# A change to a kernel

A Trainium2 kernel in Tile for eight cores. Each change is traced through the code before it is run; then its result is given, and at the end why.

## The inputs

From the reference program:

~~~python
kernel_name = 'mk_xattn_ffn_d1_seqx_r8_f5a9f1'
~~~

The reference program's inputs, by name, type and shape, before any split over the cores:

~~~text
x: bfloat16 [16, 256, 128]
ctx_1024: bfloat16 [16, 64, 128]
L0_xattn_Wk: bfloat16 [128, 128]
L0_xattn_Wv: bfloat16 [128, 128]
L0_xattn_bv: bfloat16 [128]
L0_xattn_Wq: bfloat16 [128, 128]
L0_xattn_bq: bfloat16 [128]
L0_xattn_Wo: bfloat16 [128, 128]
L0_xattn_bo: bfloat16 [128]
L0_ffn_Wr: bfloat16 [128, 8]
L0_ffn_br: bfloat16 [8]
L0_ffn_W1: bfloat16 [8, 128, 512]
L0_ffn_b1: bfloat16 [8, 512]
L0_ffn_g1: bfloat16 [8, 512]
L0_ffn_be1: bfloat16 [8, 512]
L0_ffn_W2: bfloat16 [8, 512, 128]
L0_ffn_b2: bfloat16 [8, 128]
L0_ffn_g2: bfloat16 [8, 128]
L0_ffn_be2: bfloat16 [8, 128]
~~~

## The kernel

This version passes the check below.

~~~python
import ml_dtypes
import numpy as np
from concourse import mybir
from concourse.libnrt import (
    PhysicalAddress,
    get_dma_mask_from_physical,
    logical_to_physical_core_id,
)
BF = mybir.dt.bfloat16
F16 = mybir.dt.float16
F32 = mybir.dt.float32
U32 = mybir.dt.uint32
AF = mybir.ActivationFunctionType
ALU = mybir.AluOpType
AX = mybir.AxisListType
ET = mybir.EngineType
EPS = 1e-5
CHIP = ("core_a", "core_b", "hbm")
def input_shard_spec():
    return {"x": (CHIP, None, None), "ctx_1024": (CHIP, None, None)}
def _route(arm, src_rank, dst_rank):
    base = arm.logical - arm.logical % 8
    s = logical_to_physical_core_id(base + src_rank, arm.node_id_4, trn_type="TRN2")
    d = logical_to_physical_core_id(base + dst_rank, arm.node_id_4, trn_type="TRN2")
    return PhysicalAddress.from_phys(d, node_id=arm.node_id_4), get_dma_mask_from_physical(s, d)
def kernel(tc, ins, outs):
    nc = tc.nc
    pe, act, dve, pool, sp = nc.tensor, nc.scalar, nc.vector, nc.gpsimd, nc.sync
    W = {k: ins["L0_ffn_" + k] for k in ("Wr", "br", "W1", "b1", "g1", "be1", "W2", "b2", "g2", "be2")}
    A = {k: ins["L0_xattn_" + k] for k in ("Wk", "Wv", "bv", "Wq", "bq", "Wo", "bo")}
    blob = np.zeros((128, 128 * 3 + 12 + 512), np.float32)
    eye = np.eye(128, dtype=np.float32)
    blob[:, 0:128] = eye
    blob[:, 128:256] = eye
    blob[127, 128:256] = -1.0
    blob[:, 255] = 0.0
    blob[0, 256 + 127] = 1.0
    for j in range(4):
        blob[j, 384 + j] = 1.0
        blob[j, 388 + j] = -1.0
        blob[4 + j, 388 + j] = 1.0
        blob[j, 396 + 128 * j:524 + 128 * j] = 1.0
    cdram = nc.inline_tensor(blob.astype(ml_dtypes.bfloat16), name="consts_bf")
    sb_cm = tc.sbuf_pool(name="sb", bufs=1)
    wk_cm = tc.sbuf_pool(name="wk", bufs=2)
    ps_cm = tc.psum_pool(name="ps", bufs=1)
    with sb_cm as sb, wk_cm as wk, ps_cm as ps:
        def T(shape, dt, name):
            return sb.tile(shape, dt, name=name)
        def PS(tag, shape, dt, name):
            return ps.tile(shape, dt, name=name, tag=tag, bufs={"z": 3, "h": 2, "a": 1, "s": 1, "m": 1}[tag])
        C = T([128, 908], BF, "C")
        IB = C[:, 0:128]
        X = T([128, 2, 2, 128], BF, "X")
        CTX = T([128, 128], BF, "CTX")
        WK, WQ, WV, WO = (T([128, 128], BF, n) for n in ("WK", "WQ", "WV", "WO"))
        W1 = T([128, 8, 512], BF, "W1")
        W2 = T([128, 8, 4, 128], BF, "W2")
        W1p = T([128, 8, 512], BF, "W1p")
        W2p = T([128, 8, 4, 128], BF, "W2p")
        GBR = T([16, 512], BF, "GBR")
        BQ = T([128, 2], BF, "BQ")
        BO = T([1, 128], BF, "BO")
        BR = T([1, 8], BF, "BR")
        WR = T([128, 8], BF, "WR")
        G2R = T([8, 128], BF, "G2R")
        FR = T([128, 2, 128], BF, "FR")
        B2R = T([8, 2, 128], BF, "B2R")
        ones = T([128, 128], BF, "ones")
        dve.memset(ones[:], 1.0)
        junk = T([128, 512], BF, "junk")
        dve.memset(junk[:], 0.0)
        IH = T([128, 128], F16, "IH")
        sp.dma_start(out=X[:], in_=ins["x"][:, :, :].rearrange("b (p a) d -> p b a d", a=2))
        act.dma_start(out=WQ[:], in_=A["Wq"][:, :])
        sp.dma_start(out=C[:, 0:396], in_=cdram[:, 0:396])
        act.dma_start(out=WK[:], in_=A["Wk"][:, :])
        act.preload_act_table_set("natural_log_exp_and_others")
        sp.dma_start(out=CTX[:], in_=ins["ctx_1024"][:, :, :].rearrange("b c d -> (b c) d"))
        sp.dma_start(out=WO[:], in_=A["Wo"][:, :])
        sp.dma_start(out=WV[:], in_=A["Wv"][:, :])
        pool.dma_start(out=BQ[:, 0:1], in_=A["bq"][:].rearrange("(p o) -> p o", o=1))
        pool.dma_start(out=BO[:], in_=A["bo"][:].rearrange("(o p) -> o p", o=1))
        pool.dma_start(out=BQ[:, 1:2], in_=A["bv"][:].rearrange("(p o) -> p o", o=1))
        pool.dma_start(out=GBR[0:8, :], in_=W["g1"][:, :])
        pool.dma_start(out=GBR[8:16, :], in_=W["be1"][:, :])
        pool.dma_start(out=W1p[127:128, :, :], in_=W["b1"][:, :].rearrange("(o e) f -> o e f", o=1))
        for e in range(0, 8, 2):
            sp.dma_start(out=W1[:, e:e + 2, :], in_=W["W1"][e:e + 2, :, :].rearrange("e d f -> d e f"))
            if e == 2:
                sp.dma_start(out=W2[:, 0:2], in_=W["W2"][0:2, :, :].rearrange("e (f c) d -> f e c d", c=4))
        for e in range(2, 8, 2):
            sp.dma_start(out=W2[:, e:e + 2], in_=W["W2"][e:e + 2, :, :].rearrange("e (f c) d -> f e c d", c=4))
        pool.dma_start(out=WR[:], in_=W["Wr"][:, :])
        pool.dma_start(out=BR[:], in_=W["br"][:].rearrange("(o p) -> o p", o=1))
        pool.memset(B2R[:], 0.0)
        pool.dma_start(out=C[:, 396:908], in_=cdram[:, 396:908])
        pool.memset(FR[:], 0.0)
        pool.dma_start(out=B2R[4:8], in_=W["b2"][:, :].rearrange("(g j) d -> j g d", g=2))
        pool.dma_start(out=G2R[:], in_=W["g2"][:, :])
        pool.dma_start(out=FR[4:8], in_=W["g2"][:, :].rearrange("(g j) d -> j g d", g=2))
        pool.dma_start(out=FR[8:12], in_=W["be2"][:, :].rearrange("(g j) d -> j g d", g=2))
        G2B = T([128, 2, 4, 128], BF, "G2B")
        FB = T([128, 2, 128], BF, "FB")
        pool.memset(G2B[:], 0.0)
        pool.memset(FB[:], 0.0)
        for j in range(4):
            sp.dma_start(out=G2B[4 + j:5 + j, :, j, :], in_=W["g2"][:, :].rearrange("(g j) d -> j g d", g=2)[j:j + 1])
        sp.dma_start(out=FB[8:12], in_=W["be2"][:, :].rearrange("(g j) d -> j g d", g=2))
        iota = T([128, 8], F32, "iota")
        pool.iota(iota[:], pattern=[[1, 8]], base=0, channel_multiplier=0, allow_small_or_imprecise_dtypes=True)
        eps1 = T([128, 1], F32, "eps1")
        dve.memset(eps1[:], EPS)
        one1 = T([128, 1], F32, "one1")
        dve.memset(one1[:], 1.0)
        xaT = T([128, 2, 256], F16, "xaT")
        dve.memset(xaT[:], 1.0)
        xnT = T([128, 4, 128], F16, "xnT")
        dve.memset(xnT[:], 1.0)
        VO = T([128, 2, 2, 128], F16, "VO")
        dve.memset(VO[:], 0.0)
        O512 = T([128, 32], BF, "O512")
        dve.memset(O512[:], 1.0 / 512)
        O128 = T([128, 32], BF, "O128")
        dve.memset(O128[:], 1.0 / 128)
        ONEH = T([1, 128], F16, "ONEH")
        dve.memset(ONEH[:], 1.0)
        jp = PS("z", [128, 512], F32, "jp")
        def warm(n, w=512, jp=jp):
            for _ in range(n):
                pe.matmul(jp[:, 0:w], lhsT=junk[:, 0:128], rhs=junk[:, 0:w], start=True, stop=True)
        XA = T([128, 4, 128], F16, "XA")
        XN = T([128, 4, 128], F16, "XN")
        st1 = T([128, 4, 6], F32, "st1")
        mv1 = T([128, 4, 2], F32, "mv1")
        lv1 = T([128, 4], F32, "lv1")
        rs1 = T([128, 4], F32, "rs1")
        P = T([128, 2, 2, 64], F16, "P")
        psm = T([128, 4], F32, "psm")
        nmx = T([128, 4], F32, "nmx")
        rinv = T([128, 4], F32, "rinv")
        PT = T([128, 2, 128], F16, "PT")
        X2 = T([128, 4, 128], F32, "X2")
        st2 = T([128, 4, 6], F32, "st2")
        mv2 = T([128, 4, 2], F32, "mv2")
        lv2s = T([128, 4], F32, "lv2s")
        rs2 = T([128, 4], F32, "rs2")
        def bn(b, src, st):
            for a in range(2):
                dve.bn_stats(st[:, 2 * b + a, :], src(2 * b + a))
        def ag(b, st, mv):
            for i in (2 * b, 2 * b + 1):
                dve.bn_aggr(mv[:, i, :], st[:, i, :])
        def rstd(b, mv, lv, rs):
            r = slice(2 * b, 2 * b + 2)
            act.activation(lv[:, r], mv[:, r, 1], AF.Ln, bias=eps1[:, 0:1])
            act.activation(rs[:, r], lv[:, r], AF.Exp, scale=-0.5)
        def norm(b, out, src, mv, rs):
            for i in (2 * b, 2 * b + 1):
                dve.tensor_scalar(out[:, i, :], src(i), mv[:, i, 0:1], rs[:, i:i + 1], op0=ALU.subtract, op1=ALU.mult)
        def turn(b, src, dst, tag="h"):
            tp = PS(tag, [128, 2, 128], F16, "tp")
            for a in range(2):
                pe.transpose(tp[:, a, :], src[:, 2 * b + a, :], IH[:])
            return lambda: act.copy(dst, tp[0:127, :, :])
        xs = lambda i: X[:, i // 2, i % 2, :]
        x2s = lambda i: X2[:, i, :]
        W1P = {}
        def prep_w1(e, tag="z"):
            w1_p = PS(tag, [128, 512], F32, "w1_p")
            pe.matmul(w1_p[:], lhsT=C[:, 128:256], rhs=W1[:, e, :], start=True, stop=True)
            return lambda eng=act.copy: eng(W1p[0:127, e, :], w1_p[0:127, :])
        GB = T([128, 8, 4, 2], BF, "GB")
        def prep_gb():
            gb_p = PS("m", [128, 4, 16], BF, "gb_p")
            for c in range(4):
                pe.transpose(gb_p[:, c, :], GBR[:, c::4], IB[0:16, 0:16])
            dve.tensor_copy(GB[:].rearrange("p e c s -> p c s e"), gb_p[:].rearrange("p c (s e) -> p c s e", s=2))
        def prep_w2(e):
            pool.tensor_tensor(W2p[:, e], W2[:, e], GB[:, e, :, 0:1].broadcast_to([128, 4, 128]), op=ALU.mult)
        CDB = T([128, 2, 4, 128], BF, "CDB")
        MSP = [T([128, 2, 128], BF, f"MSP{k}") for k in range(2)]
        MK = T([8, 4], F32, "MK")
        CDc = T([128, 2, 2, 4], BF, "CDc")
        def rows_a():
            cd_p = PS("a", [128, 2, 4, 2], F32, "cd_p")
            for e in range(8):
                for c in range(4):
                    pe.matmul(cd_p[:, e // 4, e % 4, :], lhsT=W2[:, e, c, :], rhs=GB[:, e, c, :], start=c == 0, stop=c == 3)
            act.copy(CDc[:].rearrange("p g s j -> p g j s"), cd_p[:])
        CDR = T([8, 2, 128], BF, "CDR")
        def rows_c():
            cdr_p = PS("a", [8, 2, 128], BF, "cdr_p")
            for g in range(2):
                pe.transpose(cdr_p[:, g, :], CDc[:, g].rearrange("p s j -> p (s j)"), IB)
            dve.tensor_tensor(CDR[:], cdr_p[:], B2R[:], op=ALU.add)
            for j in range(4):
                dve.tensor_scalar(CDB[0:8, :, j, :], CDR[:], MK[:, j:j + 1], None, op0=ALU.mult)
        G2T = T([128, 8], F32, "G2T")
        DG = T([128, 8, 128], BF, "DG")
        def prep_g2t():
            g2_p = PS("s", [128, 8], BF, "g2_p")
            pe.transpose(g2_p[:], G2R[:], IB[0:8, 0:8])
            dve.tensor_copy(G2T[:], g2_p[:])
        def prep_dg(e):
            pool.tensor_scalar(DG[:, e, :], IB, G2T[:, e:e + 1], None, op0=ALU.mult)
        WRp = T([128, 8], F16, "WRp")
        def prep_wr():
            wr_p = PS("s", [128, 8], F32, "wr_p")
            pe.matmul(wr_p[:], lhsT=C[:, 128:256], rhs=WR[:], start=True, stop=False)
            pe.matmul(wr_p[:], lhsT=C[0:1, 256:384], rhs=BR[0:1, :], start=False, stop=True)
            dve.tensor_copy(WRp[:], wr_p[:])
        LG = T([128, 4, 8], F32, "LG")
        mx8 = T([128, 4, 8], F32, "mx8")
        ix8 = T([128, 4, 8], U32, "ix8")
        ixf = T([128, 4, 2], F32, "ixf")
        dl = T([128, 4], F32, "dl")
        ex = T([128, 4], F32, "ex")
        gk = T([128, 4, 2], F32, "gk")
        exq = T([128, 4], F32, "exq")
        geq = T([128, 4, 2, 8], F32, "geq")
        gate = T([128, 4, 8], F32, "gate")
        CM = T([128, 2, 2, 2, 128], BF, "CM")
        gte = T([128, 4, 2, 8], F32, "gte")
        def router(part):
            if part == 0:
                lg_p = PS("m", [128, 4, 8], F32, "lg_p")
                for i in range(4):
                    pe.matmul(lg_p[:, i, :], lhsT=xnT[:, i, :], rhs=WRp[:], start=True, stop=True)
                dve.tensor_copy(LG[:], lg_p[:])
            elif part == 1:
                for i in range(4):
                    dve.max(mx8[:, i, :], LG[:, i, :])
                for i in range(4):
                    dve.max_index(ix8[:, i, :], mx8[:, i, :], LG[:, i, :])
                dve.tensor_tensor(dl[:], mx8[:, :, 1], mx8[:, :, 0], op=ALU.subtract)
                dve.tensor_copy(ixf[:], ix8[:, :, 0:2])
            elif part == 2:
                act.activation(ex[:], dl[:], AF.Exp)
                act.activation(exq[:], ex[:], AF.Ln, bias=one1[:, 0:1])
                act.activation(gk[:, :, 0], exq[:], AF.Exp, scale=-1.0)
                dve.tensor_tensor(geq[:], iota[:].rearrange("p (a k e) -> p a k e", a=1, k=1).broadcast_to([128, 4, 2, 8]), ixf[:].rearrange("p a (k e) -> p a k e", e=1).broadcast_to([128, 4, 2, 8]), op=ALU.is_equal)
                pool.tensor_tensor(gk[:, :, 1], gk[:, :, 0], ex[:], op=ALU.mult)
                pool.tensor_tensor(gte[:], geq[:], gk[:].rearrange("p a (k e) -> p a k e", e=1).broadcast_to([128, 4, 2, 8]), op=ALU.mult)
                pool.tensor_tensor(gate[:], gte[:, :, 0, :], gte[:, :, 1, :], op=ALU.add)
            else:
                for g in range(2):
                    pool.tensor_copy(CM[:, :, g, :, 8:12], gate[:, :, 4 * g:4 * g + 4].rearrange("p (b a) e -> p b a e", b=2))
        OUT = [T([128, 2, 128], BF, f"OUT{b}") for b in range(2)]
        RCV = [T([128, 7, 256], BF, f"RCV{b}") for b in range(2)]
        H, HQ, Z, ST, ACC, WW, WWQ, VEE, R1, R2, S2, MSB, PR, GC = ({} for _ in range(14))
        def mm1(i, hc):
            b, e = i // 8, i % 8
            xr = xnT[:, 2 * b:2 * b + 2, :].rearrange("p a t -> p (a t)")
            if hc == 0:
                H[i] = wk.tile([128, 4, 256], BF, name="H", bufs=4)
                HQ[i] = wk.tile([128, 4, 256], BF, name="HQ", bufs=4)
            hp = PS("h", [128, 2, 256], F32, "hp")
            for k in range(2):
                pe.matmul(hp[:, k, :], lhsT=W1p[:, e, 2 * hc + k::4], rhs=xr, start=True, stop=True)
            act.activation(H[i][:, 2 * hc:2 * hc + 2, :], hp[:], AF.Relu)
        def sq(i, hc):
            hs = slice(2 * hc, 2 * hc + 2)
            eng = pool if hc == 0 and 3 <= i < 15 else dve
            eng.tensor_tensor(HQ[i][:, hs, :], H[i][:, hs, :], H[i][:, hs, :], op=ALU.mult)
        HS, HQS = {}, {}
        def pair(i):
            HS[i] = wk.tile([128, 2, 256], BF, name="HS", bufs=3)
            dve.tensor_tensor(HS[i][:], H[i][:, 0:2, :], H[i][:, 2:4, :], op=ALU.add)
        def pairq(i):
            HQS[i] = wk.tile([128, 2, 256], BF, name="HQS", bufs=3)
            dve.tensor_tensor(HQS[i][:], HQ[i][:, 0:2, :], HQ[i][:, 2:4, :], op=ALU.add)
        def mm2(i):
            g, j, e = i // 4, i % 4, i % 8
            if j % 2 == 0:
                Z[g, j // 2] = PS("z", [128, 2, 256], F32, "zt")
            z = Z[g, j // 2]
            for c in range(4):
                pe.matmul(z[:, j % 2, :], lhsT=W2p[:, e, c, :], rhs=H[i][:, c, :], start=c == 0 and j % 2 == 0, stop=False)
        def stat(i):
            g, j = i // 4, i % 4
            if j == 0:
                ST[g] = PS("s", [128, 2, 2, 4, 32], F32, "st")
            n = 2 if i in HS else 4
            for s, src in ((0, HS.get(i, H[i])), (1, HQS.get(i, HQ[i]))):
                for t in range(2):
                    for c in range(n):
                        pe.matmul(ST[g][:, t, s, j, :], lhsT=src[:, c, 128 * t:128 * t + 128], rhs=O512[:], start=c == 0, stop=c == n - 1)
        def s1a(g, fill=()):
            fill = list(fill)
            st = ST[g][:, :, :, :, 0]
            MSB[g] = MSP[g % 2]
            msq = wk.tile([128, 2, 4], F32, name="msq")
            ve = wk.tile([128, 2, 4], F32, name="ve")
            lv = wk.tile([128, 2, 4], F32, name="lv")
            VEE[g] = wk.tile([128, 2, 4], F32, name="vee")
            m = wk.tile([128, 2, 4], F32, name="m")
            dve.tensor_copy(m[:], st[:, :, 0, :])
            if fill:
                fill.pop(0)()
            dve.tensor_tensor(msq[:], m[:], m[:], op=ALU.mult)
            if fill:
                fill.pop(0)()
            dve.scalar_tensor_tensor(ve[:], st[:, :, 1, :], EPS, msq[:], op0=ALU.add, op1=ALU.subtract)
            dve.tensor_scalar(ve[:], ve[:], EPS, None, op0=ALU.max)
            S1[g] = m, ve, lv
        S1 = {}
        def s1c(g):
            m, ve, lv = S1[g]
            act.activation(lv[:], ve[:], AF.Ln)
            act.activation(MSB[g][:, :, 4:8], lv[:], AF.Exp, scale=0.5)
            dve.tensor_copy(MSB[g][:, :, 0:4], m[:])
            dve.tensor_scalar(VEE[g][:], ve[:], EPS, None, op0=ALU.mult)
        def s1b(g):
            r1_p = PS("m", [128, 2, 128], BF, "r1_p")
            for t in range(2):
                pe.transpose(r1_p[:, t, :], MSB[g][:, t, :], IB)
            R1[g] = wk.tile([128, 256], BF, name="R1")
            dve.tensor_copy(R1[g][:], r1_p[:].rearrange("p t d -> p (t d)"))
        def s2u(g, k):
            for j in (2 * k, 2 * k + 1):
                pe.matmul(Z[g, k][:, j % 2, :], lhsT=CDB[:, g % 2, j, :], rhs=R1[g][:], start=False, stop=j % 2 == 1)
        def s2a(g, k, e1=act, e2=dve):
            if k == 0:
                WW[g] = wk.tile([128, 4, 256], BF, name="WW")
                WWQ[g] = wk.tile([128, 4, 256], BF, name="WWQ")
            ks = slice(2 * k, 2 * k + 2)
            if e1 is act:
                act.activation(WW[g][:, ks, :], Z[g, k][:], AF.Relu)
            else:
                dve.tensor_scalar(WW[g][:, ks, :], Z[g, k][:], 0.0, None, op0=ALU.max)
            if e2 is act:
                act.activation(WWQ[g][:, ks, :], WW[g][:, ks, :], AF.Square)
            else:
                e2.tensor_tensor(WWQ[g][:, ks, :], WW[g][:, ks, :], WW[g][:, ks, :], op=ALU.mult)
        def s2b(g):
            S2[g] = PS("m", [128, 2, 2, 4, 32], F32, "s2")
            for j in range(4):
                for s, src in ((0, WW[g]), (1, WWQ[g])):
                    for t in range(2):
                        pe.matmul(S2[g][:, t, s, j, :], lhsT=src[:, j, 128 * t:128 * t + 128], rhs=O128[:], start=True, stop=True)
        LV2, MU2 = {}, {}
        def s2c(g):
            s2 = S2[g][:, :, :, :, 0]
            msq2 = wk.tile([128, 2, 4], F32, name="msq2")
            v2 = wk.tile([128, 2, 4], F32, name="v2")
            LV2[g] = wk.tile([128, 2, 4], F32, name="lv2")
            MU2[g] = wk.tile([128, 2, 4], F32, name="mu2")
            if g >= 2:
                dve.tensor_scalar(CM[:, 1, g % 2, :, 4:8], s2[:, :, 0, :], -1.0, None, op0=ALU.mult)
            dve.tensor_copy(MU2[g][:], s2[:, :, 0, :])
            dve.tensor_tensor(msq2[:], MU2[g][:], MU2[g][:], op=ALU.mult)
            dve.tensor_tensor(v2[:], s2[:, :, 1, :], msq2[:], op=ALU.subtract)
            dve.scalar_tensor_tensor(v2[:], v2[:], 0.0, VEE[g][:], op0=ALU.max, op1=ALU.add)
            V2[g] = v2
        V2 = {}
        CMF = {g: T([128, 2, 4], F32, f"CMF{g}") for g in (2, 3)}
        def s2l(g):
            act.activation(LV2[g][:], V2[g][:], AF.Ln)
            act.activation(LV2[g][:], LV2[g][:], AF.Exp, scale=-0.5)
        def s2d(g):
            b, gg = g // 2, g % 2
            cm = CM[:, b, gg]
            gsl = gate[:, 2 * b:2 * b + 2, 4 * gg:4 * gg + 4]
            if g >= 2:
                dve.tensor_tensor(CMF[g][:], LV2[g][:], gsl, op=ALU.mult)
                return
            return [lambda: dve.tensor_tensor(cm[:, :, 0:4], LV2[g][:], gsl, op=ALU.mult),
                    lambda: dve.scalar_tensor_tensor(cm[:, :, 4:8], cm[:, :, 0:4], -1.0, MU2[g][:], op0=ALU.mult, op1=ALU.mult)]
        R2G = T([128, 256], BF, "R2G")
        def gate_rows():
            rg_p = PS("m", [128, 2, 128], BF, "rg_p")
            for t in range(2):
                pe.transpose(rg_p[:, t, :], CM[:, 1, 1, t, :], IB)
            act.copy(R2G[:], rg_p[:].rearrange("p t d -> p (t d)"))
        def s2e(g, eng=dve.tensor_copy, tag="m"):
            r2_p = PS(tag, [128, 2, 128], BF, "r2_p")
            for t in range(2):
                pe.transpose(r2_p[:, t, :], CM[:, g // 2, g % 2, t, :], IB)
            R2[g] = wk.tile([128, 256], BF, name="R2")
            eng(R2[g][:], r2_p[:].rearrange("p t d -> p (t d)"))
        BCF = {}
        def s2f(g):
            BCF[g] = wk.tile([128, 4, 256], BF, name="BCF")
            row = tc.dram_tile([4, 256], BF, name=f"row{g}")
            sp.dma_start(out=row[:, :], in_=R2[g][0:4, :])
            sp.dma_start(out=BCF[g][:], in_=row[:, :].rearrange("(o j) t -> o j t", o=1).broadcast_to([128, 4, 256]))
        def s3d(g, k, eng=dve):
            if k == 0:
                PR[g] = wk.tile([128, 4, 256], BF, name="PR")
            ks = slice(2 * k, 2 * k + 2)
            eng.tensor_tensor(PR[g][:, ks, :], BCF[g][:, ks, :], WW[g][:, ks, :], op=ALU.mult)
        def s3b(g, k):
            gg, b = g % 2, g // 2
            if k == 0:
                if gg == 0:
                    ACC[b] = PS("a", [128, 2, 128], F32, "acc")
                for t in range(2):
                    pe.matmul(ACC[b][:, t, :], lhsT=R2[g][:, 128 * t:128 * t + 128], rhs=FR[:, gg, :], start=gg == 0 and t == 0, stop=False)
            for t in range(2):
                for j in (2 * k, 2 * k + 1):
                    pe.matmul(ACC[b][:, t, :], lhsT=PR[g][:, j, 128 * t:128 * t + 128], rhs=DG[:, 4 * gg + j, :], start=False, stop=gg == 1 and j == 3 and t == 1)
        def finish(b):
            dve.tensor_tensor(OUT[b][:], ACC[b][:], X2[:, 2 * b:2 * b + 2, :], op=ALU.add)
        Y = {}
        def scaled_a(g, u):
            for j in range(4):
                for t in range(2):
                    pe.matmul(u[t][:, j, :], lhsT=WW[g][:, j, 128 * t:128 * t + 128], rhs=DG[:, 4 * (g % 2) + j, :], start=j == 0, stop=False)
            Y[g] = T([128, 2, 4, 128], BF, f"Y{g}")
            return u
        def scaled_b(g, u):
            dve.tensor_tensor(Y[g][:, 0], u[0][:], CMF[g][:, 0, :].rearrange("p (j d) -> p j d", d=1).broadcast_to([128, 4, 128]), op=ALU.mult)
            for j in range(2):
                act.mul(Y[g][:, 1, j, :], u[1][:, j, :], CMF[g][:, 1, j:j + 1])
        def scaled_d(g, u):
            dve.tensor_tensor(Y[g][:, 1, 2:4], u[1][:, 2:4, :], CMF[g][:, 1, 2:4].rearrange("p (j d) -> p j d", d=1).broadcast_to([128, 2, 128]), op=ALU.mult)
        def center(g, u):
            for t in range(2):
                pe.matmul(u[t][:], lhsT=R2[g][:, 128 * t:128 * t + 128], rhs=G2B[:, g % 2], start=False, stop=True)
        def fold(g):
            if g == 2:
                ACC[1] = PS("a", [128, 2, 128], F32, "acc")
            for t in range(2):
                pe.matmul(ACC[1][:, t, :], lhsT=(R2G if g == 3 else R2[g])[:, 128 * t:128 * t + 128], rhs=FB[:, g % 2, :], start=g == 2 and t == 0, stop=False)
        def scaled_c(g):
            for t, j in ((1, 0), (1, 1), (0, 0), (0, 1), (0, 2), (0, 3), (1, 2), (1, 3)):
                pe.matmul(ACC[1][:, t, :], lhsT=IB, rhs=Y[g][:, t, j, :], start=False, stop=g == 3 and j == 3 and t == 1)
        def nmax(b, t_p):
            dve.tensor_reduce(nmx[:, 2 * b:2 * b + 2], t_p[:], axis=AX.X, op=ALU.max, negate=True)
        def expo(b, t_p):
            for a in range(2):
                i = 2 * b + a
                act.activation(P[:, b, a, :], t_p[:, a, :], AF.Exp, bias=nmx[:, i:i + 1], accum_out=psm[:, i:i + 1])
        def scores(b, tag):
            t_p = PS(tag, [128, 2, 64], F32, "t_p")
            for a in range(2):
                pe.matmul(t_p[:, a, :], lhsT=xaT[:, b, 128 * a:128 * a + 128], rhs=MQ[:, 64 * b:64 * b + 64], start=True, stop=True)
            return t_p
        def ptrans(b, tag="h"):
            pt_p = PS(tag, [128, 128], F16, "pt_p")
            pe.transpose(pt_p[:], P[:, b].rearrange("p a k -> p (a k)"), IH[:])
            dve.tensor_copy(PT[:, b, :], pt_p[:])
            dve.reciprocal(rinv[:, 2 * b:2 * b + 2], psm[:, 2 * b:2 * b + 2])
        def attend(b, tag="s"):
            o_p = PS(tag, [128, 2, 128], F32, "o_p")
            pe.matmul(o_p[:], lhsT=PT[:, b, :], rhs=VO[:, b], start=True, stop=True)
            for a in range(2):
                i = 2 * b + a
                dve.scalar_tensor_tensor(X2[:, i, :], o_p[:, a, :], rinv[:, i:i + 1], X[:, b, a, :], op0=ALU.mult, op1=ALU.add)
        with tc.manual_schedule(engines={ET.PE, ET.Activation, ET.DVE, ET.Pool}):
            warm(6)
            bn(0, xs, st1)
            ag(0, st1, mv1)
            rstd(0, mv1, lv1, rs1)
            WQC = T([128, 128], F16, "WQC")
            dve.tensor_tensor(WQC[:, 0:127], WQ[:, 0:127], WQ[:, 127:128].broadcast_to([128, 127]), op=ALU.subtract)
            dve.bn_stats(st1[:, 2, :], X[:, 1, 0, :])
            dve.tensor_copy(IH[:], IB)
            dve.tensor_copy(WQC[:, 127:128], BQ[:, 0:1])
            norm(0, XA, xs, mv1, rs1)
            gt_p = PS("m", [128, 128], F32, "gt_p")
            pe.matmul(gt_p[:], lhsT=WK[:], rhs=WQC[:], start=True, stop=True)
            cT_p = PS("a", [128, 128], BF, "cT_p")
            pe.transpose(cT_p[:], CTX[:], IB)
            wo_p = PS("s", [128, 128], BF, "wo_p")
            pe.transpose(wo_p[:], WO[:], IB)
            GT = T([128, 128], F16, "GT")
            act.mul(GT[:], gt_p[:], float(1.0 / np.sqrt(128.0)))
            cdup = T([128, 2, 2, 64], BF, "cdup")
            act.copy(cdup[:], cT_p[:].rearrange("p (b o k) -> p b o k", b=2, o=1).broadcast_to([128, 2, 2, 64]))
            woT = T([128, 128], BF, "woT")
            dve.tensor_copy(woT[:], wo_p[:])
            x0 = turn(0, XA, xaT[0:127, 0, :].rearrange("p (a t) -> p a t", a=2))
            x0()
            m_p = PS("m", [128, 128], F32, "m_p")
            pe.matmul(m_p[:], lhsT=GT[:], rhs=cdup[:, :, 0, :], start=True, stop=True)
            dve.bn_stats(st1[:, 3, :], X[:, 1, 1, :])
            MQ = T([128, 128], F16, "MQ")
            dve.tensor_copy(MQ[:], m_p[:])
            hv_p = PS("h", [128, 128], F32, "hv_p")
            pe.matmul(hv_p[:], lhsT=WV[:], rhs=woT[:], start=True, stop=True)
            HV = T([128, 128], F16, "HV")
            act.copy(HV[:], hv_p[:])
            ag(1, st1, mv1)
            t0 = scores(0, "s")
            nmax(0, t0)
            rstd(1, mv1, lv1, rs1)
            vo_p = PS("a", [128, 2, 128], F32, "vo_p")
            for b in range(2):
                pe.matmul(vo_p[:, b, :], lhsT=cdup[:, b].rearrange("p a k -> p (a k)"), rhs=HV[:], start=True, stop=False)
                pe.matmul(vo_p[:, b, :], lhsT=ones[0:1, :], rhs=BO[0:1, :], start=False, stop=False)
                pe.matmul(vo_p[:, b, :], lhsT=BQ[:, 1:2].broadcast_to([128, 128]), rhs=woT[:], start=False, stop=True)
            expo(0, t0)
            norm(1, XA, xs, mv1, rs1)
            act.copy(VO[0:64, :, 0, :], vo_p[0:64, :, :])
            act.copy(VO[64:128, :, 1, :], vo_p[64:128, :, :])
            ptrans(0)
            w0 = prep_w1(0)
            w0()
            attend(0)
            x1 = turn(1, XA, xaT[0:127, 1, :].rearrange("p (a t) -> p a t", a=2))
            x1()
            w1 = prep_w1(1)
            w1()
            bn(0, x2s, st2)
            ag(0, st2, mv2)
            rstd(0, mv2, lv2s, rs2)
            dve.tensor_copy(MK[:], C[0:8, 388:392])
            w2 = prep_w1(2)
            prep_gb()
            warm(1)
            w2()
            t1 = scores(1, "m")
            norm(0, XN, x2s, mv2, rs2)
            warm(1)
            nmax(1, t1)
            n0 = turn(0, XN, xnT[0:127, 0:2, :])
            n0()
            prep_w2(0)
            prep_w2(1)
            w3 = prep_w1(3, "a")
            def paired(i):
                return 4 <= i < 14 and i % 4 != 3
            def sqs(i):
                if paired(i - 1) and i != 5:
                    pair(i - 1)
                    pairq(i - 1)
                sq(i, 0)
                sq(i, 1)
            for e in range(2, 8):
                prep_w2(e)
            w3(dve.tensor_copy)
            for z0 in (MSP[0], MSP[1], CDB, CM):
                dve.memset(z0[:], 0.0)
            for i in range(16):
                q, r = i // 4, i % 4
                if q >= 1 and r == 1:
                    s1a(q - 1, s2d(q - 2) if q >= 2 else [lambda: pair(i - 1), lambda: pairq(i - 1)])
                mm1(i, 0)
                mm1(i, 1)
                if i == 0:
                    expo(1, t1)
                    prep_wr()
                if i == 1:
                    prep_g2t()
                if i == 2:
                    attend(1, "m")
                if 1 <= i < 5:
                    prep_w1(3 + i, "a")(dve.tensor_copy if i < 2 else act.copy)
                if i == 2:
                    bn(1, x2s, st2)
                    ag(1, st2, mv2)
                    rstd(1, mv2, lv2s, rs2)
                if q >= 1 and r == 1:
                    s1c(q - 1)
                if q >= 2 and r == 0:
                    s2b(q - 2)
                    s2c(q - 2)
                if r == 0 or r == 3 or q == 0:
                    sqs(i)
                if i == 2:
                    norm(1, XN, x2s, mv2, rs2)
                if 4 <= i < 12 and i != 5:
                    prep_dg(i - 4)
                if i == 8:
                    prep_dg(1)
                if q >= 1 and r == 2:
                    s1b(q - 1)
                    sqs(i)
                if i >= 1:
                    mm2(i - 1)
                if q >= 2 and r == 1:
                    s2e(q - 2)
                    s2f(q - 2)
                if i == 13:
                    s3d(0, 0)
                    s3d(0, 1)
                if q >= 1 and r == 1:
                    sqs(i)
                if i == 5:
                    router(2)
                    router(3)
                if i == 3:
                    n1 = turn(1, XN, xnT[0:127, 2:4, :], "m")
                    n1()
                if i == 1:
                    ptrans(1, "m")
                if paired(i - 2):
                    stat(i - 2)
                if i >= 1 and not paired(i - 1):
                    stat(i - 1)
                if q >= 2 and r == 0:
                    s2l(q - 2)
                if i == 4:
                    router(1)
                if i == 2:
                    rows_a()
                if i == 3:
                    router(0)
                    rows_c()
                if i == 14:
                    gate_rows()
                    s3b(0, 0)
                    s3b(0, 1)
                if q >= 1 and r == 2:
                    s2u(q - 1, 0)
                    s2a(q - 1, 0)
                    s2u(q - 1, 1)
                    s2a(q - 1, 1)
                if i == 15:
                    s3d(1, 0, pool)
                    s3d(1, 1, pool)
            mm2(15)
            s2b(2)
            stat(15)
            s2c(2)
            uz = PS("z", [128, 4, 128], F32, "uz")
            jq = uz[:].rearrange("p j d -> p (j d)")
            s2e(2, act.copy)
            s1a(3)
            s1c(3)
            s2l(2)
            u2 = scaled_a(2, [PS("h", [128, 4, 128], F32, "u_p") for t in range(2)])
            center(2, u2)
            s1b(3)
            s2u(3, 0)
            s2u(3, 1)
            s2d(2)
            scaled_b(2, u2)
            s3b(1, 0)
            s3b(1, 1)
            s2a(3, 0, act, act)
            s2a(3, 1, dve, dve)
            u3 = scaled_a(3, [PS("s", [128, 4, 128], F32, "us"), uz])
            s2b(3)
            s2c(3)
            s2e(3, act.copy, "h")
            center(3, u3)
            scaled_d(2, u2)
            finish(0)
            fold(2)
            fold(3)
            scaled_c(2)
        o = outs[0][:, :, :].rearrange("(r b) (p a) d -> p r b (a d)", b=2, a=2)
        with tc.collective(replica_groups=[list(range(8))], shared_outs=[RCV[0][:], RCV[1][:]], sems=2) as cc:
            def send(arm, b):
                pa, mask = _route(arm, arm.logical % 8, 0)
                cc.remote_dma(RCV[b][:, arm.logical % 8 - 1], OUT[b][:].rearrange("p a d -> p (a d)"), remote_sem=cc.sems[b], pid=pa.pnc, routing_id=pa.rid, dma_engine_mask=mask)
            for arm in tc.SwitchCoreId([ET.Pool], n=256):
                if arm.logical % 8:
                    send(arm, 0)
                else:
                    cc.wait_entry_barrier(synchronizes=[RCV[0][:], RCV[1][:]])
            with tc.manual_schedule(engines={ET.PE, ET.Activation, ET.DVE, ET.Pool}):
                s2l(3)
                s2d(3)
                scaled_b(3, u3)
                scaled_d(3, u3)
                scaled_c(3)
                finish(1)
            for arm in tc.SwitchCoreId([ET.Pool, ET.SP], n=256):
                if arm.logical % 8:
                    send(arm, 1)
                else:
                    total = sum(_route(arm, r, 0)[1].bit_count() for r in range(1, 8))
                    for b in range(2):
                        sp.dma_start(out=o[:, 0, b], in_=OUT[b][:].rearrange("p a d -> p (a d)"))
                        cc.wait_inc(cc.sems[b], total, acquire=[RCV[b][:]])
                        sp.dma_start(out=o[:, 1:8, b], in_=RCV[b][:])
~~~

## The check

Each version is built for the chip and then run in the instruction-level simulator with its race detector on. The run must end, and the outputs must be finite and agree with the reference within bounds. A version can fail by a data race, a semaphore race, a deadlock, NaN or inf, wrong values, a read of memory that it has not written, or a refusal by the build. The simulator fills memory that was never written with NaN and refuses most reads of bytes that still belong to an earlier tile. Tile gives a tile its slot at its first write; tiles of one tag take their slots in the order in which the code first writes them, while other ready work may be reordered; a deadlock over slots is found when the kernel is built.

## Change 1, to the kernel above

~~~diff
--- before.py
+++ after.py
@@ -372,7 +372,7 @@
             rg_p = PS("m", [128, 2, 128], BF, "rg_p")
             for t in range(2):
                 pe.transpose(rg_p[:, t, :], CM[:, 1, 1, t, :], IB)
-            act.copy(R2G[:], rg_p[:].rearrange("p t d -> p (t d)"))
+            dve.tensor_copy(R2G[:], rg_p[:].rearrange("p t d -> p (t d)"))
         def s2e(g, eng=dve.tensor_copy, tag="m"):
             r2_p = PS(tag, [128, 2, 128], BF, "r2_p")
             for t in range(2):
@@ -546,7 +546,7 @@
                     prep_g2t()
                 if i == 2:
                     attend(1, "m")
-                if 1 <= i < 5:
+                if 1 <= i < 3:
                     prep_w1(3 + i, "a")(dve.tensor_copy if i < 2 else act.copy)
                 if i == 2:
                     bn(1, x2s, st2)
@@ -573,14 +573,8 @@
                 if q >= 2 and r == 1:
                     s2e(q - 2)
                     s2f(q - 2)
-                if i == 13:
-                    s3d(0, 0)
-                    s3d(0, 1)
                 if q >= 1 and r == 1:
                     sqs(i)
-                if i == 5:
-                    router(2)
-                    router(3)
                 if i == 3:
                     n1 = turn(1, XN, xnT[0:127, 2:4, :], "m")
                     n1()
@@ -592,23 +586,28 @@
                     stat(i - 1)
                 if q >= 2 and r == 0:
                     s2l(q - 2)
-                if i == 4:
+                if i == 6:
                     router(1)
+                if i == 7:
+                    router(2)
+                    router(3)
+                if 3 <= i < 5:
+                    prep_w1(3 + i, "a")(act.copy)
                 if i == 2:
                     rows_a()
                 if i == 3:
                     router(0)
                     rows_c()
-                if i == 14:
-                    gate_rows()
-                    s3b(0, 0)
-                    s3b(0, 1)
                 if q >= 1 and r == 2:
                     s2u(q - 1, 0)
                     s2a(q - 1, 0)
                     s2u(q - 1, 1)
                     s2a(q - 1, 1)
+                if i == 14:
+                    s3d(0, 0, pool)
+                    s3d(0, 1, pool)
                 if i == 15:
+                    gate_rows()
                     s3d(1, 0, pool)
                     s3d(1, 1, pool)
             mm2(15)
@@ -623,6 +622,8 @@
             s2l(2)
             u2 = scaled_a(2, [PS("h", [128, 4, 128], F32, "u_p") for t in range(2)])
             center(2, u2)
+            s3b(0, 0)
+            s3b(0, 1)
             s1b(3)
             s2u(3, 0)
             s2u(3, 1)
~~~

### Trace

1. The hunks in order.
 - `gate_rows`: the copy of `rg_p` (tag "m", one bank) into `R2G` goes from `act.copy` to `dve.tensor_copy`.
 - `prep_w1(3 + i, "a")`: the early site now runs for i = 1, 2 only (experts 4, 5).
 - `s3d(0, ...)` leaves i = 13, and `router(2)`, `router(3)` leave i = 5.
 - `router(1)` moves from i = 4 to 6 and `router(2)`, `router(3)` to i = 7. Experts 6, 7 of `prep_w1` move later in trips 3 and 4, still on tag "a".
 - `gate_rows` moves from i = 14 to 15.
 - `s3b(0, 0)`, `s3b(0, 1)` leave i = 14 (PE; `ACC[0]` on tag "a", reads of `R2[0]`, `PR[0]`).
 - `s3d(0, ...)` now runs on Pool at i = 14, after `s2a(2, ...)` (tags PR, BCF, WW).
 - `s3b(0, ...)` is put back after the loop, just after `center(2, u2)`.

2. The `gate_rows` copy. Is the operand legal? VectorE may read PSUM in bf16, and the destination `R2G` is an SBUF tile. It reads `rg_p`, written by the two transposes just before. At i = 15 the "m" slot was last held by `r1_p` of `s1b(2)` at i = 14, read by DVE there; the next "m" tile is `S2[2]` after `mm2(15)`. `CM[:, 1, 1, t, :]` holds zeros from the memset in columns 0:8 and gates in 8:12, and `s2c(3)` comes after. Only `FB` rows 8:12 are nonzero, written by `FB[8:12]` DMA. Clean.

3. `prep_w1`, tag "a", one slot. First writes in order: `vo_p`, expert 3, expert 4 (i = 1), expert 5 (i = 2), `cd_p` (i = 2), expert 6 (i = 3), `cdr_p` (i = 3), expert 7 (i = 4), then `ACC[0]`. At i = 3, is expert 6 evacuated before `cdr_p` needs the slot? `prep_w1(3 + i, "a")(act.copy)` issues its copy at once, before `rows_c`, and nothing on ACT ahead of it waits for `cdr_p`. At i = 4 likewise. No stale read.

4. The router. `router(0)` writes `LG` at i = 3; `router(1)` at i = 6 fills `mx8`, `ix8`, `dl`, `ixf`; `router(2)` and `router(3)` at i = 7 fill `gate` and `CM[..., 8:12]`. First consumer of `gate`: `s2d(0)` passed as `fill` to `s1a(1, ...)` at i = 9, since q = 2, r = 1. First transpose of `CM` for g = 0: `s2e(0)`, also i = 9. Both follow trip 7. The sequence stays write before read.

5. `s3d(0, k, pool)` at i = 14. Operands: `BCF[0]`, `WW[0]`, output `PR[0]`, all SBUF, so Pool may do it. `BCF[0]` comes from `s2f(0)` at i = 9. Now slots: WW comes from `wk` with bufs=2. `WW[0]` is first written at i = 6, `WW[1]` at i = 10, `WW[2]` at i = 14 in `s2a(2, 0)`, which now stands before the reads of `WW[0]`. Does that lock up? `WW[2]` must wait on ACT until `WW[0]` is released, so until Pool has done `s3d(0, 1, pool)`. Pool's work ahead of that is `sq(14, 0)`, which needs `H[14]`, written by `mm1(14, ...)` on ACT before `s2a(2, 0)`. `PR[0]` is the first PR tile and waits on nothing. Pool therefore gets through on its own and ACT only stalls. There is no cycle here, because reader and writer sit on different queues.

6. `s3d(1, ..., pool)` at i = 15 stays as it was: `PR[1]` takes the second PR slot, and no third PR tile is allocated, as `s3d` is called only for g = 0 and 1.

7. The relocated `s3b(0, ...)`. First its accumulator: `ACC[0]` is opened on tag "a" after expert 7, and `s3b(1, ...)` still follows it; `ACC[1]` is opened by `fold(2)` after `finish(0)`. That order holds. Next its other operand: at k = 0 it executes `lhsT=R2[g][:, 128 * t:128 * t + 128]` with g = 0, a read of `R2[0]`.

8. How long must `R2[0]` now live? `R2[g] = wk.tile([128, 256], BF, name="R2")` gives no bufs, so the pool's `bufs=2` applies. First writes: `R2[0]` at i = 9, `R2[1]` at i = 13, then `R2[2]` in `s2e(2, act.copy)` after the loop. `R2G` is a separate `sb` tile and does not enlarge the tag. So `R2[2]` needs a slot of `R2[0]` or `R2[1]`.
 `R2[1]` is read by `s3b(1, 0)`, which stands after `scaled_b(2, u2)`, later still. `R2[0]` is read by the row DMA in `s2f(0)` and by `s3b(0, 0)`. Before the change `s3b(0, 0)` at i = 14 preceded `s2e(2, act.copy)`; now it follows.

9. Is there a cycle, as there was none for WW? PE's order after `s2e(2)`'s transposes, under `manual_schedule` naming `ET.PE`, is: `scaled_a(2, ...)`, `center(2, u2)`, `s3b(0, 0)`, `s3b(0, 1)`. `center` executes `lhsT=R2[g][...]` with g = 2, so it waits for the ACT copy that writes `R2[2]`. That copy is the first write of `R2[2]` and waits for a slot. The first slot to come free is that of `R2[0]`, and its last reader is the matmul in `s3b(0, 0)`, on PE behind `center(2, u2)`.
 The chain is: `center(2)` on PE waits for the `R2[2]` copy on ACT; the copy waits for the release of `R2[0]`; the release waits for `s3b(0, 0)`; that waits behind `center(2)` on the same queue. `R2[1]` offers no way out, since `s3b(1, 0)` is further down the same queue. This closes into a cycle.

10. Could something break it? PE is in the manual schedule, so `s3b(0, 0)` keeps its written place. ACT is named there too, so the copy stays ahead of `s1c(3)` and the rest. The two conditions that matter, two R2 slots and `center` ahead of `s3b(0, 0)`, do not depend on timing.

11. Weighing. The other moves close: the router feeds its readers by trip 9, the "a" slots turn over, and `WW[0]` costs only a stall. The moved `s3b(0, ...)` holds `R2[0]` past the point where PE needs `R2[2]`. Slots are settled while the kernel is built, so the forecast is a deadlock over the R2 slots reported at build time, before any value can be computed. What remains uncertain is only whether the manual order binds PE as strictly as its name says.

Verdict before the run: it deadlocks (chance of passing: 4 in 100).

### Result

The version deadlocked.

~~~text
concourse.bass_interp.DeadlockException: Deadlock detected!
Tile R2_1169 (needed by I-1170, InstTensorCopy from kernel.py::381) is waiting for a slot of tag 'R2' (without tag= or offset=, a tile's tag is its name) of pool 'wk' (bufs=2); all of that tag's slots are held by R2_1012, R2_823.
If the tiles on a line above must be live at the same time, raise bufs= for their tag or give some of them another tag.
Core 0, ins I-1180, InstActivation from kernel.py::310 deadlocked waiting for instruction I-1170, InstTensorCopy from kernel.py::381 to start in instruction I-1180
Core 0, ins I-1181, InstActivation from kernel.py::311 deadlocked waiting for instruction I-1180, InstActivation from kernel.py::310 to complete in instruction I-1181
Core 0, ins I-1184, InstActivation from kernel.py::359 deadlocked waiting for instruction I-1181, InstActivation from kernel.py::311 to start in instruction I-1184
Core 0, ins I-1185, InstActivation from kernel.py::360 deadlocked waiting for instruction I-1184, InstActivation from kernel.py::359 to complete in instruction I-1185
Core 0, ins I-1197, InstMatmult from kernel.py::420 deadlocked waiting for instruction I-1170, InstTensorCopy from kernel.py::381 to complete in instruction I-1197
Core 0, ins I-1198, InstMatmult from kernel.py::420 deadlocked waiting for instruction I-1170, InstTensorCopy from kernel.py::381 to complete in instruction I-1198
Core 0, ins I-1198, InstMatmult from kernel.py::420 deadlocked waiting for instruction I-1197, InstMatmult from kernel.py::420 to start in instruction I-1198
Core 0, ins I-1200, InstMatmult from kernel.py::399 deadlocked waiting for instruction I-1198, InstMatmult from kernel.py::420 to start in instruction I-1200
Core 0, ins I-1201, InstMatmult from kernel.py::399 deadlocked waiting for instruction I-1200, InstMatmult from kernel.py::399 to start in instruction I-1201
Core 0, ins I-1202, InstMatmult from kernel.py::402 deadlocked waiting for instruction
~~~

## Trying a fix

Step 9 holds: R2_1169 is `R2[2]`, whose copy I-1170 at line 381 waits while R2_823 and R2_1012 hold both slots. I-1197 and I-1198 are `center(2, u2)`; I-1200, line 399, is `s3b(0, 0)` behind them. `s3b(0, ...)` must precede `center(2, u2)`.

~~~diff
--- before.py
+++ after.py
@@ -622,7 +622,7 @@
             s2l(2)
             u2 = scaled_a(2, [PS("h", [128, 4, 128], F32, "u_p") for t in range(2)])
-            center(2, u2)
             s3b(0, 0)
             s3b(0, 1)
+            center(2, u2)
             s1b(3)
             s2u(3, 0)
~~~

The last read of `R2[0]` now waits only for `PR[0]` and the free "a" bank, so it releases the slot before PE reaches `center(2, u2)`. `PR[0]` depends on Pool work that needs nothing from `R2[2]`. `R2[3]` finds `s3b(1, 0)` ahead of `center(3, u3)`. The matmul groups of `u2` and `ACC[0]` lie in different banks. A hidden fault in the moved router or the `WW` slots remains possible, but neither shows a cycle. Chance of passing: 91 in 100.

The patched version passed the check.

The run confirms that the R2 cycle is gone and that no second fault shows; nothing ran on a chip. The patch cures the fault and gives up the place after `center(2, u2)`. "must precede" is too strong: a third R2 slot would serve, and `s3b(0, 1)` does not read `R2[0]`. "waits only for `PR[0]`" is false: the two matmuls that read `R2[0]` stand ahead of those that read `PR[0]` and do not wait for it, while `scaled_a(2, ...)` stands ahead of them on PE.

## Why change 1 failed

The check's rule decides the case: a tile takes its slot at its first write, and a slot is free again only after the last use of the tile that held it. The two slots come from the pool's `bufs=2`, and the fixed order from `tc.manual_schedule`. In the passing kernel `s3b(0, 0)` ran at i = 14, before `s2e(2, act.copy)`, so PE reached the last read of `R2[0]` without needing `R2[2]`.

On a chip. The build stops while the instructions are being ordered, so no program exists and nothing reaches a chip.

The trace in hindsight. Steps 8 and 9 decided it: they named the two R2 slots and the cycle through `center(2, u2)`, which the message and the patched version bear out. Two side statements are false. Step 3 has "First writes in order: `vo_p`, expert 3", but `cT_p`, also tag "a", is written before `vo_p`. Step 4 has "First consumer of `gate`: `s2d(0)`", but the copy in `router(3)` reads `gate` first, at i = 7. Neither affects the forecast.

The doubt in step 11 about how strictly the manual order binds PE is settled: the message shows `s3b(0, 0)` waiting behind `center(2, u2)`. Step 5 found that WW brings no cycle, and the patched version passed with its two WW slots. The reason that step 5 closes with, different queues, does not exclude a cycle: the writer and the last reader of R2 also sit on different queues, ACT and PE. WW has none because nothing ahead of `s3d(0, 1, pool)` on Pool waits for `WW[2]`.

To carry over. When a reader of a rotating tile is moved later on a manually scheduled engine, count that tag's slots and check whether an earlier instruction on the same engine needs a newer tile whose first write waits for that reader.
